# A change to a kernel

A Trainium2 kernel in Tile for eight cores. Each change is traced through the code before it is run; then its result is given, and at the end why.

## The inputs

From the reference program:

~~~python
kernel_name = 'mk_macaron_d1_jaxref_r8_aba1bb'
~~~

The reference program's inputs, by name, type and shape, before any split over the cores:

~~~text
L0_attn_x: bfloat16 [16, 256, 128]
L0_attn_w_q: bfloat16 [16, 128, 64]
L0_attn_w_k: bfloat16 [16, 128, 64]
L0_attn_w_v: bfloat16 [16, 128, 64]
L0_attn_w_o: bfloat16 [1024, 128]
L0_ffn_gate_weight: bfloat16 [8, 128]
L0_ffn_ln_gamma: bfloat16 [128]
L0_ffn_ln_beta: bfloat16 [128]
L0_ffn_wi: bfloat16 [8, 128, 512]
L0_ffn_wo: bfloat16 [8, 512, 128]
L0_ffn_conf_w1: bfloat16 [64, 128]
L0_ffn_conf_b1: bfloat16 [64]
L0_ffn_conf_w2: bfloat16 [1, 64]
L0_ffn_conf_b2: bfloat16 [1]
L0_ffn_comp_w: bfloat16 [1, 128]
L0_ffn_comp_b: bfloat16 [1]
~~~

## The kernel

This version passes the check below.

~~~python
import concourse.bass as bass
import concourse.tile as tile
from concourse import mybir
from concourse.libnrt import get_dma_mask_from_physical, logical_to_physical_core_id
from concourse.masks import make_identity
F32 = mybir.dt.float32
BF = mybir.dt.bfloat16
F16 = mybir.dt.float16
ALU = mybir.AluOpType
ACTF = mybir.ActivationFunctionType
AX = mybir.AxisListType
EPS = 1e-5
NE = 8
CAP = 256
NSLOT = 1024
LIM = 128
BIG = 16384.0
RLO, RHI = 1e-30, 1e30
I32 = mybir.dt.int32
ALL = [list(range(8))]
def input_shard_spec():
    return {"L0_attn_x": (("core_a", "core_b", "hbm"), None, None)}
def kernel(tc, ins, outs):
    nc = tc.nc
    ins = {k: v[tuple(slice(None) for _ in v.shape)] for k, v in ins.items()}
    outs = [o[tuple(slice(None) for _ in o.shape)] for o in outs]
    V, S, T, G = nc.vector, nc.scalar, nc.tensor, nc.gpsimd
    with (
        tc.sbuf_pool(name="cst", bufs=1) as cst,
        tc.sbuf_pool(name="wk", bufs=1) as wk,
        tc.sbuf_pool(name="rot", bufs=2) as rot,
        tc.psum_pool(name="pa", bufs=1) as pa,
        tc.psum_pool(name="pb", bufs=1) as pb,
        tc.manual_schedule(engines={mybir.EngineType.PE, mybir.EngineType.Activation, mybir.EngineType.DVE}),
    ):
        def psA(k, dtype=F32, w=1024):
            return pa.tile([128, w], dtype, name=f"psA{k}", tag=f"psA{k}", offset=4096 * k)
        def psE(k):
            return pa.tile([128, 512], F32, name=f"psE{k}", tag=f"psE{k}", offset=2048 * k)
        def psB(k, dtype=F32, w=512):
            return pb.tile([128, w], dtype, name=f"psB{k}", tag=f"psB{k}")
        X = wk.tile([128, 4, 128], BF, name="X")
        gw = cst.tile([10, 128], BF, name="gw")
        nc.sync.dma_start(out=X[:].rearrange("p (b r) h -> p b r h", b=2),
                          in_=ins["L0_attn_x"].rearrange("b (p r) h -> p b r h", r=2))
        nc.scalar.dma_start(out=gw[0:8, :], in_=ins["L0_ffn_gate_weight"])
        nc.scalar.dma_start(out=gw[8:9, :], in_=ins["L0_ffn_ln_gamma"].rearrange("(o h) -> o h", o=1))
        nc.sync.dma_start(out=gw[9:10, :], in_=ins["L0_ffn_ln_beta"].rearrange("(o h) -> o h", o=1))
        WI = cst.tile([128, NE, 512], BF, name="WI")
        WO = cst.tile([128, NE, 4, 128], BF, name="WO")
        nc.sync.dma_start(out=WI[:], in_=ins["L0_ffn_wi"].rearrange("e h i -> h e i"))
        nc.sync.dma_start(out=WO[:], in_=ins["L0_ffn_wo"].rearrange("e (p c) h -> p e c h", c=4))
        WQ = cst.tile([128, 16, 64], BF, name="WQ")
        WK = cst.tile([128, 16, 64], BF, name="WK")
        WV = cst.tile([128, 16, 64], BF, name="WV")
        WP = cst.tile([128, 8, 128], BF, name="WP")
        WIv = WI[:].rearrange("h e (i c) -> h e i c", c=4)
        S.preload_act_table_set("natural_log_exp_and_others")
        ones = cst.tile([128, 512], BF, name="ones")
        V.memset(ones[:], 1.0)
        eps1 = cst.tile([128, 1], F32, name="eps1")
        V.memset(eps1[:], EPS)
        eps2 = cst.tile([128, 1], F32, name="eps2")
        V.memset(eps2[:], EPS * EPS)
        pid = V.partition_id()
        idb = cst.tile([128, 128], BF, name="idb")
        make_identity(nc, idb[:])
        tie = cst.tile([128, NE], F32, name="tie")
        G.iota(tie[:], pattern=[[1, NE]], base=0, channel_multiplier=0, allow_small_or_imprecise_dtypes=True)
        us = cst.tile([128, 128], BF, name="us")
        G.affine_select(out=us[:], in_=ones[:, 0:128], pattern=[[1, 128]], compare_op=ALU.is_gt, fill=0.0,
                        base=0, channel_multiplier=-1)
        ui = cst.tile([128, 128], BF, name="ui")
        G.affine_select(out=ui[:], in_=ones[:, 0:128], pattern=[[1, 128]], compare_op=ALU.is_ge, fill=0.0,
                        base=0, channel_multiplier=-1)
        usb = cst.tile([128, 128], BF, name="usb")
        G.affine_select(out=usb[:], in_=us[:], pattern=[[1, 128]], compare_op=ALU.not_equal, fill=-BIG,
                        base=0, channel_multiplier=-1)
        c1 = cst.tile([128, 16], BF, name="c1")
        G.memset(c1[:], 1.0 / 128)
        bigc = cst.tile([128, 32], BF, name="bigc")
        G.memset(bigc[:], BIG / 128)
        ec = cst.tile([128, 2, 8], BF, name="ec")
        G.iota(ec[:], pattern=[[0, 2], [1, 8]], base=0, channel_multiplier=0, allow_small_or_imprecise_dtypes=True)
        class Moe:
            pass
        def warm(n, k, w=512):
            p = psB(k)
            for _ in range(n):
                T.matmul(p[:, 0:w], ones[:, 0:128], ones[:, 0:w], start=True, stop=True)
        def m_new(x, nm, banks=None):
            M = Moe()
            M.x, M.nm, M.bk = x, nm, banks
            for f in ("st", "mv", "r", "nb", "xn", "xnT", "mx", "oh", "base", "pl", "pr", "cnt", "rx", "pd"):
                setattr(M, f, {})
            M.rkd = []
            M.rkt = wk.tile([128, 4, 8], F32, name=nm + "rkt")
            M.gkt = wk.tile([128, 4], F32, name=nm + "gkt")
            M.slot = wk.tile([128, 4], F32, name=nm + "slot")
            M.dt = wk.tile([128, 4, 8], F32, name=nm + "dt")
            return M
        def tl(M, f, b, shape, dt=F32):
            if b in getattr(M, f):
                return getattr(M, f)[b]
            t = wk.tile(shape, dt, name=f"{M.nm}{f}{b}")
            getattr(M, f)[b] = t
            return t
        def m_stat(M, b, i):
            if i == 0:
                tl(M, "st", b, [128, 2, 6])
                tl(M, "mv", b, [128, 2, 2])
            V.bn_stats(out=M.st[b][:, i, :], in_=M.x[b][:, i, :])
            if i == 1:
                for k in range(2):
                    V.bn_aggr(out=M.mv[b][:, k, :], in_=M.st[b][:, k, :])
        def m_rs(M, b, two=True):
            a = wk.tile([128, 2], F32, name=f"{M.nm}a{b}")
            if two:
                S.activation(a[:], M.mv[b][:, :, 1], ACTF.Ln, scale=1.0 + EPS, bias=eps2[:])
            else:
                S.activation(a[:], M.mv[b][:, :, 1], ACTF.Ln, bias=eps1[:])
            S.activation(tl(M, "rx", b, [128, 2])[:], a[:], ACTF.Exp, scale=-0.5)
            if not two:
                M.r[b] = M.rx[b]
        def m_r1(M, b):
            a = wk.tile([128, 2], F32, name=f"{M.nm}a1{b}")
            S.activation(a[:], M.mv[b][:, :, 1], ACTF.Ln, bias=eps1[:])
            S.activation(tl(M, "r", b, [128, 2])[:], a[:], ACTF.Exp, scale=-0.5)
        def m_xn(M, b, engines):
            r, mv = M.rx[b], M.mv[b]
            xn = tl(M, "xn", b, [128, 2, 128], BF)
            if "S" in engines:
                nb = tl(M, "nb", b, [128, 2])
                V.scalar_tensor_tensor(out=nb[:], in0=mv[:, :, 0], scalar=-1.0, in1=r[:], op0=ALU.mult,
                                       op1=ALU.mult)
            for i in range(2):
                if engines[i] == "S":
                    S.activation(xn[:, i, :], M.x[b][:, i, :], ACTF.Identity, scale=r[:, i:i + 1],
                                 bias=nb[:, i:i + 1])
                else:
                    (V if engines[i] == "V" else G).tensor_scalar(
                        out=xn[:, i, :], in0=M.x[b][:, i, :], scalar1=mv[:, i, 0:1], scalar2=r[:, i:i + 1],
                        op0=ALU.subtract, op1=ALU.mult)
        def m_tr(M, b, k, on_act=False):
            pt = psB(k, BF, 1024)
            for i in range(2):
                T.transpose(pt[:, i * 128:(i + 1) * 128], M.xn[b][:, i, :], idb[:])
            xnT = tl(M, "xnT", b, [128, 256], BF)
            (S.copy if on_act else V.tensor_copy)(xnT[:], pt[:, 0:256])
        def mm(o, l, rr, st=False, last=False):
            T.matmul(o, l, rr, start=st, stop=last, skip_group_check=True)
        def m_logit(M, b, k):
            pl = M.pl[b] = psB(k)
            for i, g in enumerate((bh, bl)):
                mm(pl[:, 0:16], ones[:, 0:128], g[:].rearrange("p j e -> p (j e)"), st=i == 0)
            for i in range(2):
                for g in (gh, gl):
                    mm(pl[:, 8 * i:8 * i + 8], M.xnT[b][:, i * 128:(i + 1) * 128], g[:], last=g is gl)
        def b8(t2):
            return t2.unsqueeze(2).to_broadcast([128, 2, 8])
        def be(t8):
            return t8.unsqueeze(1).to_broadcast([128, 2, 8])
        def m_top(M, b):
            L = M.pl[b][:, 0:16].rearrange("p (j e) -> p j e", j=2)
            mx = tl(M, "mx", b, [128, 2])
            V.tensor_reduce(out=mx[:], in_=L, axis=AX.X, op=ALU.max)
            oh = tl(M, "oh", b, [128, 2, 8], BF)
            V.tensor_tensor(out=oh[:], in0=L, in1=b8(mx[:]), op=ALU.is_ge)
            d = M.dt[:, 2 * b:2 * b + 2, :]
            V.tensor_tensor(out=d, in0=L, in1=b8(mx[:]), op=ALU.subtract)
            S.activation(d, d, ACTF.Exp)
        def m_rank0(M, b, k):
            pr = M.pr[b] = psB(k)
            mm(pr[:, 0:32], ones[:, 0:128], bigc[:], st=True)
            mm(pr[:, 16:32].rearrange("p (j e) -> p j e", j=2), ones[:, 0:128], ec[:])
            mm(pr[:, 16:32], ones[:, 0:128], c1[:])
            if b == 1:
                for q in range(2):
                    mm(pr[:, 0:32].rearrange("p (g e) -> p g e", g=4), ones[:, 0:128],
                       M.oh[0][:, q, :].unsqueeze(1).to_broadcast([128, 4, 8]))
        def m_rank(M, b, k=None):
            pr = M.pr[b]
            oh = M.oh[b]
            both = pr[:, 0:32].rearrange("p (r j e) -> p r j e", r=2, j=2)
            mm(pr[:, 0:32].rearrange("p (r f) -> p r f", r=2), usb[:],
               oh[:].rearrange("p j e -> p (j e)").unsqueeze(1).to_broadcast([128, 2, 16]))
            mm(both[:, :, 0, :], us[:], be(oh[:, 1, :]))
            mm(both[:, :, 1, :], ui[:], be(oh[:, 0, :]), last=True)
            if b == 1:
                pc = psB(k)
                for q in range(4):
                    mm(pc[:, 0:8], ones[:, 0:128], M.oh[q // 2][:, q % 2, :], st=q == 0, last=q == 3)
                S.copy(tl(M, "cnt", 0, [128, 8])[:], pc[:, 0:8])
        def m_slot(M, b):
            pr = M.pr[b]
            m4 = wk.tile([128, 4], F32, name=f"{M.nm}sl{b}")
            V.tensor_reduce(out=m4[:], in_=pr[:, 0:32].rearrange("p (g e) -> p g e", g=4), axis=AX.X, op=ALU.min)
            if b == 1:
                M.over = wk.tile([128, 1], F32, name=M.nm + "ov")
                V.tensor_reduce(out=M.over[:], in_=M.cnt[0][:], axis=AX.X, op=ALU.max)
            V.scalar_tensor_tensor(out=M.slot[:, 2 * b:2 * b + 2], in0=m4[:, 0:2], scalar=float(LIM), in1=m4[:, 2:4],
                                   op0=ALU.is_lt, op1=ALU.mult)
            if b == 1:
                M.flag = wk.tile([128, 1], I32, name=M.nm + "flag")
                V.tensor_scalar(out=M.flag[:], in0=M.over[:], scalar1=float(LIM), scalar2=None, op0=ALU.is_gt)
                M.s16 = wk.tile([128, 4], F16, name=M.nm + "s16")
                V.tensor_copy(M.s16[:], M.slot[:])
        def m_rk(M, b):
            V.tensor_copy(M.rkt[:, 2 * b:2 * b + 2, :], M.pr[b][:, 0:16].rearrange("p (j e) -> p j e", j=2))
        def m_base(M, b):
            hr = wk.tile([128, 2, 2], F32, name=f"{M.nm}hr{b}")
            G.tensor_scalar(out=hr[:, 0, :], in0=M.r[b][:, 0:2], scalar1=0.5, scalar2=1.0, op0=ALU.mult, op1=ALU.add)
            G.tensor_tensor(out=hr[:, 1, :], in0=M.mv[b][:, :, 0], in1=M.r[b][:, 0:2], op=ALU.mult)
            G.tensor_scalar(out=hr[:, 1, :], in0=hr[:, 1, :], scalar1=-0.5, scalar2=None, op0=ALU.mult)
            base = tl(M, "base", b, [128, 2, 128])
            for i in range(2):
                G.tensor_scalar(out=base[:, i, :], in0=M.x[b][:, i, :], scalar1=hr[:, 0, i:i + 1],
                                scalar2=hr[:, 1, i:i + 1], op0=ALU.mult, op1=ALU.add)
        def m_dsel(M, hf, j, eng=V):
            eng.tensor_scalar(out=M.D[:, hf, j, :], in0=iota[:, hf * 512:(hf + 1) * 512],
                            scalar1=M.slot[:, j:j + 1], scalar2=None, op0=ALU.is_equal)
        def m_disp(M, hf, j):
            if j == 0:
                M.pd[hf] = psB(M.bk[hf])
            T.matmul(M.pd[hf][:], M.xn[j // 2][:, j % 2, :], M.D[:, hf, j, :], start=j == 0, stop=j == 3)
        def second(M):
            r2 = wk.tile([128, 4, 8], F32, name="o_r2", tag="o_r2")
            for b in range(2):
                rb = r2[:, 2 * b:2 * b + 2, :]
                V.tensor_scalar(out=rb, in0=M.rkt[:, 2 * b:2 * b + 2, :], scalar1=float(LIM - 1), scalar2=0.0, op0=ALU.subtract,
                                op1=ALU.max)
                V.tensor_tensor(out=rb, in0=rb, in1=M.oh[b][:], op=ALU.mult)
            with tc.For_i(0, NE, 1) as e:
                s2 = wk.tile([128, 4], F32, name="o_s2", tag="o_s2")
                V.tensor_copy(s2[:], r2[:, :, bass.ds(e, 1)].rearrange("p j o -> p (j o)"))
                D2 = wk.tile([128, 4, 128], BF, name="o_D2", tag="o_D2")
                p2 = psB(M.bk[2])
                c2 = psA(1, BF, 2048)
                for j in range(4):
                    V.tensor_scalar(out=D2[:, j, :], in0=iota[:, 0:128], scalar1=s2[:, j:j + 1], scalar2=None,
                                    op0=ALU.is_equal)
                    T.matmul(p2[:, 0:128], M.xn[j // 2][:, j % 2, :], D2[:, j, :], start=j == 0, stop=j == 3)
                for j in range(4):
                    T.transpose(c2[:, j * 128:(j + 1) * 128], D2[:, j, :], idb[:])
                C2 = wk.tile([128, 512], BF, name="o_C2", tag="o_C2")
                V.tensor_copy(C2[:], c2[:, 0:512])
                X2 = wk.tile([128, 128], BF, name="o_X2", tag="o_X2")
                V.tensor_scalar(out=X2[:], in0=p2[:, 0:128], scalar1=gam, scalar2=bet, op0=ALU.mult, op1=ALU.add)
                wi2 = wk.tile([128, 512], BF, name="o_wi", tag="o_wi")
                V.tensor_copy(wi2[:], WI[:, bass.ds(e, 1), :].rearrange("h o i -> h (o i)"))
                wo2 = wk.tile([128, 4, 128], BF, name="o_wo", tag="o_wo")
                V.tensor_copy(wo2[:], WO[:, bass.ds(e, 1), :, :].rearrange("p o c h -> p (o c) h"))
                wi2v = wi2[:].rearrange("h (i c) -> h i c", c=4)
                h2 = psA(0)
                for c in range(4):
                    T.matmul(h2[:, c * 128:(c + 1) * 128], wi2v[:, :, c], X2[:], start=True, stop=True)
                H2 = wk.tile([128, 4, 128], BF, name="o_H2", tag="o_H2")
                S.activation(H2[:].rearrange("p c t -> p (c t)"), h2[:, 0:512], ACTF.Gelu)
                o2 = p2[:, 128:256]
                for c in range(4):
                    T.matmul(o2, H2[:, c, :], wo2[:, c, :], start=c == 0, stop=c == 3)
                e2 = wk.tile([128, 128], BF, name="o_e2", tag="o_e2")
                V.tensor_copy(e2[:], o2)
                q2 = h2
                for j in range(4):
                    T.matmul(q2[:, j * 128:(j + 1) * 128], C2[:, j * 128:(j + 1) * 128], e2[:], start=True, stop=True)
                for j in range(4):
                    V.scalar_tensor_tensor(out=M.base[j // 2][:, j % 2, :], in0=q2[:, j * 128:(j + 1) * 128],
                                           scalar=M.gkt[:, j:j + 1], in1=M.base[j // 2][:, j % 2, :], op0=ALU.mult, op1=ALU.add)
        def m_alloc(M):
            M.D = wk.tile([128, 2, 4, 512], BF, name="D", tag="D")
            M.XT = [wk.tile([128, w], BF, name=f"XT{i}", tag=f"XT{i}") for i, w in enumerate((256, 256, 256, 256))]
            M.C = wk.tile([128, NE, 512], BF, name="C", tag="C")
        def m_main(M, emit, done, last=False):
            nm = M.nm
            D, XT, C = M.D, M.XT, M.C
            cnt = M.cnt[0]
            every = wk.tile([128, 8, 8], F32, name=nm + "every")
            with tc.collective(replica_groups=ALL, shared_outs=[every[:]], sems=1) as cc:
                (rs,) = cc.sems
                cc.remote_dma_broadcast_einops(every[:], cnt[:], remote_sem=rs, repeat="R p e -> S p R e")
                cc.wait_inc(rs, 16, acquire=[every[:]])
            S.preload_act_table(ACTF.Gelu)
            phs, eos, pos = {}, {}, {}
            sm = wk.tile([128, 4], F32, name=nm + "sm")
            off = wk.tile([128, 8], F32, name=nm + "off")
            em = wk.tile([128, 8, 8], F32, name=nm + "em")
            wt = wk.tile([128, 4], F32, name=nm + "wt")
            gr = wk.tile([128, 4, 8], F32, name=nm + "gr")
            def onehots(k):
                for e in (2 * k, 2 * k + 1):
                    V.tensor_scalar(out=C[:, e, :], in0=bc[:], scalar1=pidx[:, e:e + 1], scalar2=None, op0=ALU.is_equal)
            def gates(k):
                if k == 0:
                    V.tensor_reduce(out=sm[:], in_=M.dt[:], axis=AX.X, op=ALU.add)
                    V.tensor_tensor(out=em[:], in0=every[:].rearrange("p r e -> p e r"),
                                    in1=mask[:].unsqueeze(1).to_broadcast([128, 8, 8]), op=ALU.mult)
                elif k == 1:
                    V.reciprocal(wt[:], sm[:])
                    V.tensor_reduce(out=off[:], in_=em[:], axis=AX.X, op=ALU.add)
                elif k == 2:
                    V.tensor_tensor(out=gr[:], in0=M.rkt[:], in1=off[:].unsqueeze(1).to_broadcast([128, 4, 8]),
                                    op=ALU.add)
                    V.tensor_scalar(out=gr[:], in0=gr[:], scalar1=float(CAP), scalar2=0.5, op0=ALU.is_lt, op1=ALU.mult)
                else:
                    V.tensor_reduce(out=M.gkt[:], in_=gr[:], axis=AX.X, op=ALU.add)
                    V.tensor_tensor(out=M.gkt[:], in0=M.gkt[:], in1=wt[:], op=ALU.mult)
            def ffn1(e):
                ph = phs[e] = psE(e % 4)
                for c in range(4):
                    T.matmul(ph[:, c * 128:(c + 1) * 128], WIv[:, e, :, c], XT[e // 2][:, (e % 2) * 128:(e % 2 + 1) * 128],
                             start=True, stop=True)
                H = Hs[e] = rot.tile([128, 4, 128], BF, name="H", bufs=6)
                S.activation(H[:].rearrange("p c t -> p (c t)"), ph[:], ACTF.Gelu)
            Hs = {}
            def ffn2(e):
                if e % 2 == 0:
                    pos[e // 2] = psB(M.bk[2 + e // 2 % 2])
                po = pos[e // 2]
                for c in range(4):
                    T.matmul(po[:, (e % 2) * 128:(e % 2 + 1) * 128], Hs[e][:, c, :], WO[:, e, c, :],
                             start=c == 0, stop=c == 3)
            def evac(k):
                eo = eos[k] = rot.tile([128, 256], BF, name="eo", bufs=3)
                V.tensor_copy(eo[:], pos[k][:, 0:256])
            def disp(js, hf):
                js = [j for j in js if (hf, j) not in done]
                for j in js:
                    m_dsel(M, hf, j)
                return js
            for j in disp(range(4), 0):
                m_disp(M, 0, j)
            pbc = psB(M.bk[3], F16, 1024)
            for j in range(4):
                T.transpose(pbc[:, j * 128:(j + 1) * 128], M.s16[:, j:j + 1].to_broadcast([128, 128]), id16[:])
            bc = wk.tile([128, 512], F16, name=nm + "bc")
            for b in range(2):
                if b not in M.rkd:
                    m_rk(M, b)
            more = nc.values_load(M.flag[0:1, 0:1], min_val=0, max_val=1)
            def xt(k):
                S.activation(XT[k][:], M.pd[0][:, k * 256:(k + 1) * 256], ACTF.Identity, scale=gam, bias=bet)
            xt(0)
            for b in range(2):
                if b not in M.base:
                    m_base(M, b)
            with tc.If(more > 0):
                for k in range(4):
                    gates(k)
                second(M)
            js = disp(range(4), 1)
            for j in js[:2]:
                m_disp(M, 1, j)
            xt(1)
            ffn1(0)
            for j in js[2:]:
                m_disp(M, 1, j)
            ffn1(1)
            V.tensor_copy(bc[:], pbc[:, 0:512])
            onehots(0)
            for k in (2, 3):
                V.tensor_scalar(out=XT[k][:], in0=M.pd[1][:, (k - 2) * 256:(k - 1) * 256], scalar1=gam, scalar2=bet,
                                op0=ALU.mult, op1=ALU.add)
            ffn1(2)
            ffn1(3)
            onehots(1)
            ffn2(0)
            ffn1(4)
            ffn2(1)
            ffn1(5)
            evac(0)
            onehots(2)
            ffn2(2)
            ffn1(6)
            ffn2(3)
            ffn1(7)
            gates(0)
            evac(1)
            gates(1)
            onehots(3)
            pcs = [psB(M.bk[0]), psB(M.bk[1])]
            def comb(k, b):
                for i in range(2):
                    for a in range(2):
                        j = 2 * b + i
                        T.matmul(pcs[b][:, i * 128:(i + 1) * 128], C[:, 2 * k + a, j * 128:(j + 1) * 128],
                                 eos[k][:, a * 128:(a + 1) * 128], start=(k == 0 and a == 0 and i == 0),
                                 stop=(k == 3 and a == 1), skip_group_check=True)
            comb(0, 0)
            comb(0, 1)
            ffn2(4)
            ffn2(5)
            evac(2)
            gates(2)
            ffn2(6)
            ffn2(7)
            evac(3)
            gates(3)
            comb(1, 0)
            comb(1, 1)
            comb(2, 0)
            comb(3, 0)
            comb(2, 1)
            comb(3, 1)
            if not last:
                S.preload_act_table_set("natural_log_exp_and_others")
            for b in range(2):
                for i in range(2):
                    emit(2 * b + i, pcs[b][:, i * 128:(i + 1) * 128], M.gkt[:, 2 * b + i:2 * b + i + 1], M.base[b][:, i, :])
        M1 = m_new([X[:, 0:2, :], X[:, 2:4, :]], "m1", (1, 3, 2, 0))
        for j in range(4):
            m_stat(M1, j // 2, j % 2)
        pgw = psB(0, BF, 1024)
        T.transpose(pgw[:, 0:10], gw[:], idb[0:10, 0:10])
        gate10 = cst.tile([128, 10], F32, name="gate10")
        S.copy(gate10[:], pgw[:, 0:10])
        gate, gam, bet = gate10[:, 0:8], gate10[:, 8:9], gate10[:, 9:10]
        gg = cst.tile([128, 8], F32, name="gg")
        G.tensor_scalar(out=gg[:], in0=gate, scalar1=gam, scalar2=None, op0=ALU.mult)
        gh = cst.tile([128, 8], BF, name="gh")
        gl = cst.tile([128, 8], BF, name="gl")
        G.tensor_copy(gh[:], gg[:])
        G.tensor_tensor(out=gl[:], in0=gg[:], in1=gh[:], op=ALU.subtract)
        bg = cst.tile([128, 8], F32, name="bg")
        G.tensor_scalar(out=bg[:], in0=gate, scalar1=bet, scalar2=None, op0=ALU.mult)
        G.tensor_scalar(out=tie[:], in0=tie[:], scalar1=-(2.0 ** -24), scalar2=None, op0=ALU.mult)
        G.tensor_tensor(out=bg[:], in0=bg[:], in1=tie[:], op=ALU.add)
        bh = cst.tile([128, 2, 8], BF, name="bh")
        bl = cst.tile([128, 2, 8], BF, name="bl")
        bgb = bg[:].unsqueeze(1).to_broadcast([128, 2, 8])
        G.tensor_copy(bh[:], bgb)
        G.tensor_tensor(out=bl[:], in0=bgb, in1=bh[:], op=ALU.subtract)
        m_rs(M1, 0)
        m_rs(M1, 1)
        iota = cst.tile([128, NSLOT], F16, name="iota")
        G.iota(iota[:], pattern=[[1, NSLOT]], base=1, channel_multiplier=0, allow_small_or_imprecise_dtypes=True)
        id16 = cst.tile([128, 128], F16, name="id16")
        G.tensor_copy(id16[:], idb[:])
        pidx = cst.tile([128, NE], F32, name="pidx")
        G.iota(pidx[:], pattern=[[128, NE]], base=1, channel_multiplier=1, allow_small_or_imprecise_dtypes=True)
        mtab = cst.tile([128, 8, 8], F32, name="mtab")
        G.memset(mtab[:], 1.0)
        G.affine_select(out=mtab[:], in_=mtab[:], pattern=[[1, 8], [-1, 8]], compare_op=ALU.is_gt, fill=0.0,
                        base=0, channel_multiplier=0)
        vaug = wk.tile([128, 4, 16, 65], BF, name="vaug")
        G.memset(vaug[:, :, :, 64:65], 1.0)
        m_xn(M1, 0, "VS")
        m_xn(M1, 1, "VS")
        m_r1(M1, 0)
        m_r1(M1, 1)
        warm(4, 3)
        m_tr(M1, 0, 1)
        m_tr(M1, 1, 2)
        warm(1, 3)
        m_logit(M1, 0, 0)
        m_logit(M1, 1, 1)
        m_rank0(M1, 0, 3)
        m_top(M1, 0)
        m_top(M1, 1)
        warm(1, 2)
        m_rank(M1, 0)
        m_rank0(M1, 1, 2)
        m_rank(M1, 1, 0)
        warm(3, 1)
        mask = cst.tile([128, 8], F32, name="mask")
        V.tensor_copy(mask[:], mtab[:, bass.ds(pid, 1), :].rearrange("p a r -> p (a r)"))
        m_slot(M1, 0)
        m_rk(M1, 0)
        M1.rkd.append(0)
        m_slot(M1, 1)
        for w, src in ((WQ, ins["L0_attn_w_q"].rearrange("h d k -> d h k")),
                       (WK, ins["L0_attn_w_k"].rearrange("h d k -> d h k")),
                       (WV, ins["L0_attn_w_v"].rearrange("h d k -> d h k")),
                       (WP, ins["L0_attn_w_o"].rearrange("(c p) d -> p c d", p=128))):
            V.memset(w[0:1, 0, 0:1], 0.0)
            nc.sync.dma_start(out=w[:], in_=src)
        m_alloc(M1)
        x1 = [wk.tile([128, 2, 128], F32, name=f"x1{b}") for b in range(2)]
        A = m_new(x1, "at")
        def emit1(j, pcj, wkj, basej):
            b, i = divmod(j, 2)
            V.scalar_tensor_tensor(out=x1[b][:, i, :], in0=pcj, scalar=wkj, in1=basej, op0=ALU.mult, op1=ALU.add)
            if i == 1:
                if b == 1:
                    m_xn(A, 0, "VS")
                m_stat(A, b, 0)
                m_stat(A, b, 1)
                m_rs(A, b, two=False)
        m_main(M1, emit1, ())
        base2 = {}
        x2 = [wk.tile([128, 2, 128], F32, name=f"x2{b}") for b in range(2)]
        QK = wk.tile([128, 16, 512], BF, name="QK")
        wqf = WQ[:].rearrange("d h k -> d (h k)")
        wkf = WK[:].rearrange("d h k -> d (h k)")
        wvf = WV[:].rearrange("d h k -> d (h k)")
        def a_base(b):
            hr = wk.tile([128, 2, 2], F32, name=f"athr{b}")
            G.tensor_scalar(out=hr[:, 0, :], in0=A.r[b][:, 0:2], scalar1=1.0, scalar2=None, op0=ALU.add)
            G.tensor_tensor(out=hr[:, 1, :], in0=A.mv[b][:, :, 0], in1=A.r[b][:, 0:2], op=ALU.mult)
            G.tensor_scalar(out=hr[:, 1, :], in0=hr[:, 1, :], scalar1=-1.0, scalar2=None, op0=ALU.mult)
            bs = base2[b] = wk.tile([128, 2, 128], F32, name=f"base2{b}")
            for i in range(2):
                G.tensor_scalar(out=bs[:, i, :], in0=x1[b][:, i, :], scalar1=hr[:, 0, i:i + 1],
                                scalar2=hr[:, 1, i:i + 1], op0=ALU.mult, op1=ALU.add)
        def vproj(j, hf):
            p = psB(3)
            T.matmul(p[:], A.xnT[j // 2][:, (j % 2) * 128:(j % 2 + 1) * 128], wvf[:, hf * 512:(hf + 1) * 512],
                     start=True, stop=True)
            S.copy(vaug[:, j, hf * 8:(hf + 1) * 8, 0:64], p[:].rearrange("p (h k) -> p h k", h=8))
        def qkproj(u):
            b, hp = divmod(u, 8)
            p = psB(0 if u == 0 else 2)
            ps = (p, psB(1) if u == 0 else p)
            for i, w in enumerate((wqf, wkf)):
                T.matmul(ps[i][:, i * 256:(i + 1) * 256], w[:, hp * 128:(hp + 1) * 128], A.xnT[b][:], start=True,
                         stop=True)
            if u == 0:
                V.tensor_copy(QK[:, u, 0:256], ps[0][:, 0:256])
                S.copy(QK[:, u, 256:512], ps[1][:, 256:512])
            else:
                V.tensor_copy(QK[:, u, :], p[:])
        PTs, zns, zts, paccs = {}, {}, {}, {}
        rcs = wk.tile([128, 16, 4], F32, name="rcs")
        def score(u):
            ps = psA(u % 2)
            for mi in range(2):
                for a in range(2):
                    T.matmul(ps[:, a * 512 + mi * 256:a * 512 + mi * 256 + 256],
                             QK[64 * a:64 * a + 64, u, 256 + mi * 128:256 + mi * 128 + 128],
                             QK[64 * a:64 * a + 64, u, 0:256], start=True, stop=True)
            PT = PTs[u] = rot.tile([128, 2, 2, 256], BF, name="PT", bufs=3)
            S.activation(PT[:].rearrange("p a m q -> p (a m q)"), ps[:], ACTF.Exp, scale=0.125)
        def pv(u, mid=None):
            b, hp = divmod(u, 8)
            PT = PTs[u]
            pz = psB(u % 2)
            for qt in range(2):
                for a in range(2):
                    o = (qt * 2 + a) * 65
                    for mi in range(2):
                        T.matmul(pz[:, o:o + 65], PT[:, a, mi, qt * 128:(qt + 1) * 128],
                                 vaug[:, 2 * b + mi, 2 * hp + a, :], start=mi == 0, stop=mi == 1)
            pzv = pz[:, 0:260].rearrange("p (g k) -> p g k", g=4)
            rc = rcs[:, u, :]
            V.reciprocal(rc, pzv[:, :, 64])
            if mid:
                mid()
            if hp % 2 == 0:
                zns[u // 2] = rot.tile([128, 2, 256], BF, name="zn", bufs=3)
            V.tensor_tensor(out=zns[u // 2][:, :, (hp % 2) * 128:(hp % 2 + 1) * 128].rearrange(
                                "p q (a k) -> p q a k", a=2),
                            in0=pzv[:, :, 0:64].rearrange("p (q a) k -> p q a k", q=2),
                            in1=rc.rearrange("p (q a) -> p q a", q=2).unsqueeze(3).to_broadcast([128, 2, 2, 64]),
                            op=ALU.mult)
        def ztr(g, k, on_act=False):
            pzt = psB(k, BF, 1024)
            for qt in range(2):
                for c in range(2):
                    T.transpose(pzt[:, (qt * 2 + c) * 128:(qt * 2 + c + 1) * 128],
                                zns[g][:, qt, c * 128:(c + 1) * 128], idb[:])
            zT = zts[g] = rot.tile([128, 512], BF, name="zT", bufs=6)
            (S.copy if on_act else V.tensor_copy)(zT[:], pzt[:, 0:512])
        def zproj(g):
            b, k = divmod(g, 4)
            if k == 0:
                paccs[b] = psB(0 if b else 2)
            po = paccs[b]
            for qt in range(2):
                for c in range(2):
                    mm(po[:, qt * 128:(qt + 1) * 128], zts[g][:, (qt * 2 + c) * 128:(qt * 2 + c + 1) * 128],
                       WP[:, 2 * k + c, :], st=k == 0 and c == 0 and qt == 0, last=k == 3 and c == 1)
        M3 = m_new(x2, "m3", (0, 3, 2, 1))
        fin = [wk.tile([128, 7, 256], BF, name=f"fin{b}") for b in range(2)]
        def clear_fin(k):
            for f in fin:
                V.memset(f[0:1, k, 0:1], 0.0)
                G.memset(f[:, k, :], 0.0)
        def zout(b, *its):
            for i in its or range(2):
                V.tensor_tensor(out=x2[b][:, i, :], in0=paccs[b][:, i * 128:(i + 1) * 128], in1=base2[b][:, i, :],
                                op=ALU.add)
        def attn_max():
            QKF = QK[:].rearrange("p u t -> p (u t)")
            VF = vaug[:].rearrange("p j h k -> p j (h k)")
            Z2 = wk.tile([128, 4, 1024], BF, name="g_Z")
            with tc.For_i(0, 8, 1) as hp:
                qk = wk.tile([128, 2, 512], BF, name="g_q", tag="g_q")
                vd = wk.tile([128, 4, 130], BF, name="g_v", tag="g_v")
                for b in range(2):
                    V.tensor_copy(qk[:, b, :], QKF[:, bass.ds(hp * 512 + b * 4096, 512)])
                V.tensor_copy(vd[:], VF[:, :, bass.ds(hp * 130, 130)])
                for b in range(2):
                    for a in range(2):
                        for qt in range(2):
                            p = slice(64 * a, 64 * a + 64)
                            ps = psB(2)
                            T.matmul(ps[:, 0:256], qk[p, b, qt * 128:qt * 128 + 128],
                                     qk[p, b, 256:512], start=True, stop=True)
                            nm = wk.tile([128, 1], F32, name="g_nm", tag="g_nm")
                            V.tensor_reduce(out=nm[:], in_=ps[:, 0:256], axis=AX.X, op=ALU.max)
                            V.tensor_scalar(out=nm[:], in0=nm[:], scalar1=-0.125, scalar2=None, op0=ALU.mult)
                            P = wk.tile([128, 256], BF, name="g_P", tag="g_P")
                            S.activation(P[:], ps[:, 0:256], ACTF.Exp, scale=0.125, bias=nm[:])
                            pt = psB(3, BF, 1024)
                            for mi in range(2):
                                T.transpose(pt[:, mi * 128:(mi + 1) * 128], P[:, mi * 128:(mi + 1) * 128], idb[:])
                            PT = wk.tile([128, 256], BF, name="g_PT", tag="g_PT")
                            V.tensor_copy(PT[:], pt[:, 0:256])
                            pz = psB(0)
                            for mi in range(2):
                                T.matmul(pz[:, 0:65], PT[:, mi * 128:(mi + 1) * 128],
                                         vd[:, 2 * b + mi, a * 65:a * 65 + 65],
                                         start=mi == 0, stop=mi == 1)
                            rc = wk.tile([128, 1], F32, name="g_rc", tag="g_rc")
                            V.reciprocal(rc[:], pz[:, 64:65])
                            V.tensor_scalar(out=Z2[:, 2 * b + qt, bass.ds(hp * 128 + a * 64, 64)],
                                            in0=pz[:, 0:64], scalar1=rc[:], scalar2=None, op0=ALU.mult)
            for j in range(4):
                zt = wk.tile([128, 1024], BF, name="g_zt", tag="g_zt")
                pt = psB(3, BF, 1024)
                for c in range(8):
                    T.transpose(pt[:, c * 128:(c + 1) * 128], Z2[:, j, c * 128:(c + 1) * 128], idb[:])
                V.tensor_copy(zt[:], pt[:])
                po = psB(0)
                for c in range(8):
                    T.matmul(po[:, 0:128], zt[:, c * 128:(c + 1) * 128], WP[:, c, :], start=c == 0, stop=c == 7)
                V.tensor_tensor(out=x2[j // 2][:, j % 2, :], in0=po[:, 0:128], in1=base2[j // 2][:, j % 2, :], op=ALU.add)
        m_xn(A, 1, "GG")
        warm(8, 0)
        m_tr(A, 0, 2)
        warm(1, 3)
        qkproj(0)
        vproj(0, 0)
        qkproj(1)
        score(0)
        vproj(1, 0)
        qkproj(2)
        a_base(0)
        a_base(1)
        mids = {1: (0, 1), 3: (1, 1), 5: (2, 0), 7: (3, 0), 9: (2, 1), 11: (3, 1)}
        todo = {
            2: [lambda: clear_fin(0), lambda: clear_fin(1)],
            4: [lambda: clear_fin(2)],
            5: [lambda: clear_fin(3)],
            6: [lambda: clear_fin(4)],
            7: [lambda: clear_fin(5)],
            8: [lambda: clear_fin(6)],
            13: [lambda: zproj(0), lambda: zproj(1)],
            14: [lambda: zproj(2), lambda: zproj(3)],
            15: [lambda: m_alloc(M3)],
        }
        for u in range(16):
            if u + 1 < 16:
                score(u + 1)
            if u in mids:
                vproj(*mids[u])
            def mid():
                if u >= 4 and u % 2 == 0:
                    ztr((u - 4) // 2, 3)
                if u == 2:
                    m_tr(A, 1, 3)
                if u + 3 < 16:
                    qkproj(u + 3)
                if u == 15:
                    zout(0, 0)
            if u > 0:
                pv(u - 1, mid)
            else:
                mid()
            for f in todo.get(u, ()):
                f()
        inr = wk.tile([128, 64], BF, name="inr")
        aflag = wk.tile([128, 1], I32, name="aflag")
        def in_range(k):
            rcf = rcs[:].rearrange("p u g -> p (u g)")
            if k == 0:
                return V.tensor_scalar(out=inr[:], in0=rcf, scalar1=RLO, scalar2=None, op0=ALU.is_ge)
            V.scalar_tensor_tensor(out=inr[:], in0=rcf, scalar=RHI, in1=inr[:], op0=ALU.is_le, op1=ALU.mult)
        pv(15, lambda: zout(0, 1))
        ztr(6, 3, True)
        in_range(0)
        m_stat(M3, 0, 0)
        in_range(1)
        m_stat(M3, 0, 1)
        m_rs(M3, 0)
        zproj(4)
        ztr(7, 3)
        zproj(5)
        pok = psB(1)
        T.matmul(pok[:, 0:64], ones[:, 0:128], inr[:], start=True, stop=True)
        lowest = wk.tile([128, 1], F32, name="lowest")
        V.tensor_reduce(out=lowest[:], in_=pok[:, 0:64], axis=AX.X, op=ALU.min)
        m_xn(M3, 0, "VG")
        V.tensor_scalar(out=aflag[:], in0=lowest[:], scalar1=127.5, scalar2=None, op0=ALU.is_lt)
        m_r1(M3, 0)
        m_base(M3, 0)
        zproj(6)
        zproj(7)
        zout(1)
        m_tr(M3, 0, 2, True)
        warm(4, 1)
        m_stat(M3, 1, 0)
        m_stat(M3, 1, 1)
        m_rs(M3, 1)
        unsafe = nc.values_load(aflag[0:1, 0:1], min_val=0, max_val=1)
        with tc.If(unsafe > 0):
            attn_max()
            for b in range(2):
                m_stat(M3, b, 0)
                m_stat(M3, b, 1)
                m_rs(M3, b)
            m_xn(M3, 0, "SG")
            m_tr(M3, 0, 2)
            m_r1(M3, 0)
            m_base(M3, 0)
        m_logit(M3, 0, 2)
        m_rank0(M3, 0, 3)
        m_xn(M3, 1, "VS")
        m_top(M3, 0)
        warm(1, 0)
        m_tr(M3, 1, 1)
        m_rank(M3, 0)
        m_r1(M3, 1)
        warm(1, 0)
        m_rank0(M3, 1, 2)
        m_slot(M3, 0)
        m_logit(M3, 1, 1)
        warm(2, 0)
        m_top(M3, 1)
        m_dsel(M3, 0, 0)
        m_rank(M3, 1, 1)
        m_disp(M3, 0, 0)
        warm(2, 1)
        m_slot(M3, 1)
        m_dsel(M3, 0, 1)
        m_disp(M3, 0, 1)
        x3 = [wk.tile([128, 2, 128], BF, name=f"x3{b}") for b in range(2)]
        def emit3(j, pcj, wkj, basej):
            V.scalar_tensor_tensor(out=x3[j // 2][:, j % 2, :], in0=pcj, scalar=wkj, in1=basej, op0=ALU.mult, op1=ALU.add)
        m_main(M3, emit3, ((0, 0), (0, 1)), last=True)
        o = outs[0].rearrange("(r b) (p a) h -> p r b (a h)", b=2, a=2)
        with tc.collective(replica_groups=ALL, shared_outs=[fin[0][:], fin[1][:]], sems=2) as cc:
            for arm in tc.SwitchCoreId([mybir.EngineType.Pool], n=128):
                rank = arm.logical % 8
                phys = [logical_to_physical_core_id(arm.logical - rank + q) for q in range(8)]
                masks = [get_dma_mask_from_physical(phys[q], phys[0]) for q in range(8)]
                if rank:
                    for b in range(2):
                        cc.remote_dma(fin[b][:, rank - 1, :], x3[b][:].rearrange("p j h -> p (j h)"),
                                      remote_sem=cc.sems[b], pid=phys[0] % 8, routing_id=arm.pa.rid,
                                      dma_engine_mask=masks[rank])
                else:
                    cc.wait_entry_barrier(synchronizes=[fin[0][:], fin[1][:]])
                    for b in range(2):
                        cc.wait_inc(cc.sems[b], sum(bin(m).count("1") for m in masks[1:]), acquire=[fin[b][:]])
        for b in range(2):
            nc.scalar.dma_start(out=o[:, 0, b], in_=x3[b][:].rearrange("p a h -> p (a h)"))
        for b in range(2):
            nc.sync.dma_start(out=o[:, 1:8, b], in_=fin[b][:])
~~~

## The check

Each version is built for the chip and then run in the instruction-level simulator with its race detector on. The run must end, and the outputs must be finite and agree with the reference within bounds. A version can fail by a data race, a semaphore race, a deadlock, NaN or inf, wrong values, a read of memory that it has not written, or a refusal by the build. The simulator fills memory that was never written with NaN and refuses most reads of bytes that still belong to an earlier tile. Tile gives a tile its slot at its first write; tiles of one tag take their slots in the order in which the code first writes them, while other ready work may be reordered; a deadlock over slots is found when the kernel is built.

## Change 1, to the kernel above

~~~diff
--- before.py
+++ after.py
@@ -76,9 +76,9 @@
         usb = cst.tile([128, 128], BF, name="usb")
         G.affine_select(out=usb[:], in_=us[:], pattern=[[1, 128]], compare_op=ALU.not_equal, fill=-BIG,
                         base=0, channel_multiplier=-1)
-        c1 = cst.tile([128, 16], BF, name="c1")
+        c1 = cst.tile([128, 32], BF, name="c1")
         G.memset(c1[:], 1.0 / 128)
-        bigc = cst.tile([128, 32], BF, name="bigc")
+        bigc = cst.tile([128, 64], BF, name="bigc")
         G.memset(bigc[:], BIG / 128)
         ec = cst.tile([128, 2, 8], BF, name="ec")
         G.iota(ec[:], pattern=[[0, 2], [1, 8]], base=0, channel_multiplier=0, allow_small_or_imprecise_dtypes=True)
@@ -91,12 +91,15 @@
         def m_new(x, nm, banks=None):
             M = Moe()
             M.x, M.nm, M.bk = x, nm, banks
-            for f in ("st", "mv", "r", "nb", "xn", "xnT", "mx", "oh", "base", "pl", "pr", "cnt", "rx", "pd"):
+            for f in ("st", "mv", "r", "nb", "xn", "xnT", "mx", "base", "pl", "pr", "cnt", "rx", "pd"):
                 setattr(M, f, {})
             M.rkd = []
+            M.flag = None
             M.rkt = wk.tile([128, 4, 8], F32, name=nm + "rkt")
             M.gkt = wk.tile([128, 4], F32, name=nm + "gkt")
             M.slot = wk.tile([128, 4], F32, name=nm + "slot")
+            M.oht = wk.tile([128, 4, 8], BF, name=nm + "oh")
+            M.oh = [M.oht[:, 0:2, :], M.oht[:, 2:4, :]]
             M.dt = wk.tile([128, 4, 8], F32, name=nm + "dt")
             return M
         def tl(M, f, b, shape, dt=F32):
@@ -164,16 +167,16 @@
             L = M.pl[b][:, 0:16].rearrange("p (j e) -> p j e", j=2)
             mx = tl(M, "mx", b, [128, 2])
             V.tensor_reduce(out=mx[:], in_=L, axis=AX.X, op=ALU.max)
-            oh = tl(M, "oh", b, [128, 2, 8], BF)
-            V.tensor_tensor(out=oh[:], in0=L, in1=b8(mx[:]), op=ALU.is_ge)
+            oh = M.oh[b]
+            V.tensor_tensor(out=oh, in0=L, in1=b8(mx[:]), op=ALU.is_ge)
             d = M.dt[:, 2 * b:2 * b + 2, :]
             V.tensor_tensor(out=d, in0=L, in1=b8(mx[:]), op=ALU.subtract)
             S.activation(d, d, ACTF.Exp)
         def m_rank0(M, b, k):
             pr = M.pr[b] = psB(k)
-            mm(pr[:, 0:32], ones[:, 0:128], bigc[:], st=True)
+            mm(pr[:, 0:32], ones[:, 0:128], bigc[:, 0:32], st=True)
             mm(pr[:, 16:32].rearrange("p (j e) -> p j e", j=2), ones[:, 0:128], ec[:])
-            mm(pr[:, 16:32], ones[:, 0:128], c1[:])
+            mm(pr[:, 16:32], ones[:, 0:128], c1[:, 0:16])
             if b == 1:
                 for q in range(2):
                     mm(pr[:, 0:32].rearrange("p (g e) -> p g e", g=4), ones[:, 0:128],
@@ -183,14 +186,11 @@
             oh = M.oh[b]
             both = pr[:, 0:32].rearrange("p (r j e) -> p r j e", r=2, j=2)
             mm(pr[:, 0:32].rearrange("p (r f) -> p r f", r=2), usb[:],
-               oh[:].rearrange("p j e -> p (j e)").unsqueeze(1).to_broadcast([128, 2, 16]))
+               oh.rearrange("p j e -> p (j e)").unsqueeze(1).to_broadcast([128, 2, 16]))
             mm(both[:, :, 0, :], us[:], be(oh[:, 1, :]))
             mm(both[:, :, 1, :], ui[:], be(oh[:, 0, :]), last=True)
             if b == 1:
-                pc = psB(k)
-                for q in range(4):
-                    mm(pc[:, 0:8], ones[:, 0:128], M.oh[q // 2][:, q % 2, :], st=q == 0, last=q == 3)
-                S.copy(tl(M, "cnt", 0, [128, 8])[:], pc[:, 0:8])
+                m_count(M, k)
         def m_slot(M, b):
             pr = M.pr[b]
             m4 = wk.tile([128, 4], F32, name=f"{M.nm}sl{b}")
@@ -201,10 +201,60 @@
             V.scalar_tensor_tensor(out=M.slot[:, 2 * b:2 * b + 2], in0=m4[:, 0:2], scalar=float(LIM), in1=m4[:, 2:4],
                                    op0=ALU.is_lt, op1=ALU.mult)
             if b == 1:
+                m_flag(M)
+                M.s16 = wk.tile([128, 4], F16, name=M.nm + "s16")
+                V.tensor_copy(M.s16[:], M.slot[:])
+        def m_count(M, k):
+            pc = psB(k)
+            for q in range(4):
+                mm(pc[:, 0:8], ones[:, 0:128], M.oht[:, q, :], st=q == 0, last=q == 3)
+            S.copy(tl(M, "cnt", 0, [128, 8])[:], pc[:, 0:8])
+        def m_gate2(M, kl, kr, kc):
+            pl = psB(kl)
+            for i, g in enumerate((bh, bl)):
+                mm(pl[:, 0:32].rearrange("p (g e) -> p g e", g=4), ones[:, 0:128],
+                   g[:, 0, :].unsqueeze(1).to_broadcast([128, 4, 8]), st=i == 0)
+            for j in range(4):
+                for g in (gh, gl):
+                    mm(pl[:, 8 * j:8 * j + 8], M.xnT[j // 2][:, (j % 2) * 128:(j % 2 + 1) * 128], g[:], last=g is gl)
+            pr = psB(kr)
+            mm(pr[:, 0:64], ones[:, 0:128], bigc[:], st=True)
+            mm(pr[:, 32:64].rearrange("p (g e) -> p g e", g=4), ones[:, 0:128],
+               ec[:, 0, :].unsqueeze(1).to_broadcast([128, 4, 8]))
+            mm(pr[:, 32:64], ones[:, 0:128], c1[:])
+            L = pl[:, 0:32].rearrange("p (j e) -> p j e", j=4)
+            mx = wk.tile([128, 4], F32, name=M.nm + "mx")
+            V.tensor_reduce(out=mx[:], in_=L, axis=AX.X, op=ALU.max)
+            mxb = mx[:].unsqueeze(2).to_broadcast([128, 4, 8])
+            V.tensor_tensor(out=M.oht[:], in0=L, in1=mxb, op=ALU.is_ge)
+            V.tensor_tensor(out=M.dt[:], in0=L, in1=mxb, op=ALU.subtract)
+            S.activation(M.dt[:], M.dt[:], ACTF.Exp)
+            warm(1, kc)
+            R = pr[:, 0:64].rearrange("p (r b j e) -> p r b j e", r=2, b=2, j=2)
+            O = M.oht[:].rearrange("p (b j) e -> p b j e", b=2)
+            mm(pr[:, 0:64].rearrange("p (r f) -> p r f", r=2), usb[:],
+               M.oht[:].rearrange("p j e -> p (j e)").unsqueeze(1).to_broadcast([128, 2, 32]))
+            for b in range(2):
+                mm(R[:, :, b, 0, :], us[:], be(O[:, b, 1, :]))
+                mm(R[:, :, b, 1, :], ui[:], be(O[:, b, 0, :]))
+            for r in range(2):
+                for q in range(2):
+                    mm(R[:, r, 1, :, :], ones[:, 0:128], be(O[:, 0, q, :]), last=r == q == 1)
+            m_count(M, kc)
+            m8 = wk.tile([128, 8], F32, name=M.nm + "m8")
+            V.tensor_reduce(out=m8[:], in_=pr[:, 0:64].rearrange("p (g e) -> p g e", g=8), axis=AX.X, op=ALU.min)
+            M.over = wk.tile([128, 1], F32, name=M.nm + "ov")
+            V.tensor_copy(M.rkt[:], pr[:, 0:32].rearrange("p (j e) -> p j e", j=4))
+            V.scalar_tensor_tensor(out=M.slot[:], in0=m8[:, 0:4], scalar=float(LIM), in1=m8[:, 4:8],
+                                   op0=ALU.is_lt, op1=ALU.mult)
+            V.tensor_reduce(out=M.over[:], in_=M.cnt[0][:], axis=AX.X, op=ALU.max)
+            M.s16 = wk.tile([128, 4], F16, name=M.nm + "s16")
+            V.tensor_copy(M.s16[:], M.slot[:])
+            M.rkd = [0, 1]
+        def m_flag(M):
+            if M.flag is None:
                 M.flag = wk.tile([128, 1], I32, name=M.nm + "flag")
                 V.tensor_scalar(out=M.flag[:], in0=M.over[:], scalar1=float(LIM), scalar2=None, op0=ALU.is_gt)
-                M.s16 = wk.tile([128, 4], F16, name=M.nm + "s16")
-                V.tensor_copy(M.s16[:], M.slot[:])
         def m_rk(M, b):
             V.tensor_copy(M.rkt[:, 2 * b:2 * b + 2, :], M.pr[b][:, 0:16].rearrange("p (j e) -> p j e", j=2))
         def m_base(M, b):
@@ -229,7 +279,7 @@
                 rb = r2[:, 2 * b:2 * b + 2, :]
                 V.tensor_scalar(out=rb, in0=M.rkt[:, 2 * b:2 * b + 2, :], scalar1=float(LIM - 1), scalar2=0.0, op0=ALU.subtract,
                                 op1=ALU.max)
-                V.tensor_tensor(out=rb, in0=rb, in1=M.oh[b][:], op=ALU.mult)
+                V.tensor_tensor(out=rb, in0=rb, in1=M.oh[b], op=ALU.mult)
             with tc.For_i(0, NE, 1) as e:
                 s2 = wk.tile([128, 4], F32, name="o_s2", tag="o_s2")
                 V.tensor_copy(s2[:], r2[:, :, bass.ds(e, 1)].rearrange("p j o -> p (j o)"))
@@ -337,6 +387,7 @@
             for b in range(2):
                 if b not in M.rkd:
                     m_rk(M, b)
+            m_flag(M)
             more = nc.values_load(M.flag[0:1, 0:1], min_val=0, max_val=1)
             def xt(k):
                 S.activation(XT[k][:], M.pd[0][:, k * 256:(k + 1) * 256], ACTF.Identity, scale=gam, bias=bet)
@@ -374,10 +425,9 @@
             ffn1(6)
             ffn2(3)
             ffn1(7)
+            evac(1)
             gates(0)
-            evac(1)
             gates(1)
-            onehots(3)
             pcs = [psB(M.bk[0]), psB(M.bk[1])]
             def comb(k, b):
                 for i in range(2):
@@ -386,22 +436,20 @@
                         T.matmul(pcs[b][:, i * 128:(i + 1) * 128], C[:, 2 * k + a, j * 128:(j + 1) * 128],
                                  eos[k][:, a * 128:(a + 1) * 128], start=(k == 0 and a == 0 and i == 0),
                                  stop=(k == 3 and a == 1), skip_group_check=True)
-            comb(0, 0)
-            comb(0, 1)
             ffn2(4)
             ffn2(5)
             evac(2)
-            gates(2)
+            onehots(3)
+            comb(0, 0)
             ffn2(6)
             ffn2(7)
             evac(3)
+            gates(2)
             gates(3)
-            comb(1, 0)
-            comb(1, 1)
-            comb(2, 0)
-            comb(3, 0)
-            comb(2, 1)
-            comb(3, 1)
+            for b in range(2):
+                for k in range(4):
+                    if b or k:
+                        comb(k, b)
             if not last:
                 S.preload_act_table_set("natural_log_exp_and_others")
             for b in range(2):
@@ -410,6 +458,7 @@
         M1 = m_new([X[:, 0:2, :], X[:, 2:4, :]], "m1", (1, 3, 2, 0))
         for j in range(4):
             m_stat(M1, j // 2, j % 2)
+        warm(6, 3)
         pgw = psB(0, BF, 1024)
         T.transpose(pgw[:, 0:10], gw[:], idb[0:10, 0:10])
         gate10 = cst.tile([128, 10], F32, name="gate10")
@@ -444,30 +493,17 @@
                         base=0, channel_multiplier=0)
         vaug = wk.tile([128, 4, 16, 65], BF, name="vaug")
         G.memset(vaug[:, :, :, 64:65], 1.0)
-        m_xn(M1, 0, "VS")
-        m_xn(M1, 1, "VS")
+        m_xn(M1, 0, "VV")
+        m_xn(M1, 1, "VV")
         m_r1(M1, 0)
         m_r1(M1, 1)
-        warm(4, 3)
+        warm(3, 3)
         m_tr(M1, 0, 1)
         m_tr(M1, 1, 2)
-        warm(1, 3)
-        m_logit(M1, 0, 0)
-        m_logit(M1, 1, 1)
-        m_rank0(M1, 0, 3)
-        m_top(M1, 0)
-        m_top(M1, 1)
-        warm(1, 2)
-        m_rank(M1, 0)
-        m_rank0(M1, 1, 2)
-        m_rank(M1, 1, 0)
-        warm(3, 1)
         mask = cst.tile([128, 8], F32, name="mask")
         V.tensor_copy(mask[:], mtab[:, bass.ds(pid, 1), :].rearrange("p a r -> p (a r)"))
-        m_slot(M1, 0)
-        m_rk(M1, 0)
-        M1.rkd.append(0)
-        m_slot(M1, 1)
+        m_gate2(M1, 0, 3, 2)
+        warm(2, 1)
         for w, src in ((WQ, ins["L0_attn_w_q"].rearrange("h d k -> d h k")),
                        (WK, ins["L0_attn_w_k"].rearrange("h d k -> d h k")),
                        (WV, ins["L0_attn_w_v"].rearrange("h d k -> d h k")),
@@ -482,7 +518,7 @@
             V.scalar_tensor_tensor(out=x1[b][:, i, :], in0=pcj, scalar=wkj, in1=basej, op0=ALU.mult, op1=ALU.add)
             if i == 1:
                 if b == 1:
-                    m_xn(A, 0, "VS")
+                    m_xn(A, 0, "VV")
                 m_stat(A, b, 0)
                 m_stat(A, b, 1)
                 m_rs(A, b, two=False)
~~~

### Trace

1. Hunks in order.
- `c1` widens to [128, 32] and `bigc` to [128, 64], BF.
- `m_new` drops the "oh" dict, sets `M.flag = None`, and adds tile `M.oht` [128, 4, 8] with two slices in the list `M.oh`.
- `m_top`, `m_rank0`, `m_rank` and `second` use those slices; `bigc` and `c1` are sliced to their old widths.
- The counting code moves into `m_count`, the flag into `m_flag`. New `m_gate2` does both halves of the routing with `pl`, `pr` and a count bank.
- `m_main`: a call of `m_flag`; `evac(1)` goes before `gates(0)`; `onehots(3)` moves after `evac(2)`; `comb(0, 0)` moves after `onehots(3)`; `comb(0, 1)` moves into the final loop; `gates(2)` moves after `evac(3)`.
- M1 prologue: `warm(6, 3)`, `m_xn` with "VV", and `m_gate2(M1, 0, 3, 2)` in place of the split routing.
- `emit1` uses "VV" for A.

2. `M.oh` slices. Does every user accept an AP instead of a tile? `m_top` writes `out=oh`; `m_rank` uses `oh.rearrange(...)` and `oh[:, 1, :]`; `m_rank0` uses `M.oh[0][:, q, :]`; `second` uses `in1=M.oh[b]`. All are AP operations. M1 writes `M.oht[:]` whole in `m_gate2`; M3 writes both halves through `m_top` before `m_rank(M3, 1, 1)` counts. No unwritten read here.

3. `m_gate2` shapes. `pl[:, 0:32]` as (4, 8) receives `g[:, 0, :]` broadcast to [128, 4, 8]. The first matmul has `st=i == 0`, covering columns 0..31, and later matmuls add onto set bits. `pr[:, 0:64]` opens with 64-wide `bigc`, columns 32:64 then gain 128 times the expert numbers and 32-wide `c1` (1/128, contracted over 128 partitions, gives 1). `R` is (r, b, j, e) = 2·2·2·8 = 64. `R[:, :, b, 0, :]` is [128, 2, 8], matching `be(O[:, b, 1, :])`; `R[:, r, 1, :, :]` is [128, 2, 8], matching `be(O[:, 0, q, :])`. Half 1 thus gets both one-hots of half 0, as `m_rank0` with b == 1 did. The min over e gives m8 columns 0:4 as rank and 4:8 as slot, the same expression as in `m_slot`. The values agree.

4. PSUM tags in the prologue. `pgw` is psB0 and is read by `S.copy` before `pl` takes psB0. `warm(3, 3)` precedes `pr` in psB3. `m_tr(M1, 1, 2)` is copied out by DVE before `warm(1, kc)` takes psB2, and `m_count` takes psB2 after that. In each case the last reader stands earlier in the code than the next tile's first write. There is no cycle among these banks.

5. "VV" in `m_xn`: the `nb` tile is skipped and no "S" branch reads it. For A, `A.rx[0]` comes from `m_rs(A, 0, two=False)` at j = 1, before `m_xn(A, 0, "VV")` at j = 3. For M3, "SG" inside the If still builds `nb` itself. These reads all have writers.

6. `m_flag`: for M1 it runs in `m_main` before `values_load`, after `M.over` was written. For M3, `m_slot(M3, 1)` made it already, and `if M.flag is None` skips the second build. `M1.rkd = [0, 1]` skips `m_rk`, whose `M.pr[b]` M1 no longer has; `rkt` was copied from `pr[:, 0:32]`. Closed.

7. PSUM in the tail of `m_main`. For M1, bk = (1, 3, 2, 0). pos[0] takes psB2, pos[1] psB0, pos[2] psB2 at `ffn2(4)` after `evac(0)`, and pos[3] psB0 at `ffn2(6)` after `evac(1)`. pcs take psB1 and psB3, whose `pd` tiles were read by `xt` and by the XT[2], XT[3] writes earlier. The start flag still falls on the first matmul of each bank: `comb(0, 0)` for pcs[0], `comb(0, 1)` for pcs[1]. The column-128 group of i = 1 finds clear bits and overwrites. The accumulation stays sound if the order can run.

8. The `eo` slots. The line is `eo = eos[k] = rot.tile([128, 256], BF, name="eo", bufs=3)`. Four tiles are made per `m_main`, with three slots. In M1: evac(0) takes slot 0, evac(1) slot 1, evac(2) slot 2. evac(3) needs a slot back, and the first candidate is that of eos[0], which is free only after all its readers. Who reads eos[0]? `comb(0, 0)` and `comb(0, 1)`. In the earlier code both stood before `ffn2(4)`, ahead of evac(3). Where do they stand now?

9. New code order from `ffn2(4)`: ffn2(4), ffn2(5), evac(2), onehots(3), comb(0, 0), ffn2(6), ffn2(7), evac(3), gates(2), gates(3), then the loop. The loop by hand: b = 0, k = 0 is skipped by `if b or k`; then comb(1, 0), comb(2, 0), comb(3, 0); then b = 1: comb(0, 1), comb(1, 1), comb(2, 1), comb(3, 1). So the last reader of eos[0] is comb(0, 1), the fourth comb of the loop, written after evac(3).

10. Can another slot open sooner? eos[1] is read by comb(1, 0) and comb(1, 1), eos[2] by comb(2, 0) and comb(2, 1). The b = 1 halves all come after comb(0, 1). So no slot comes free before comb(0, 1) has run.

11. Following the waits. DVE: `V.tensor_copy(eo[:], pos[3][:, 0:256])` waits for the end of comb(0, 1). PE: comb(0, 1) stands behind comb(3, 0), and `manual_schedule` names PE, Activation and DVE, so these keep code order. comb(3, 0) reads `eos[3][:, a * 128:(a + 1) * 128]`, which evac(3) writes. Thus evac(3) waits for comb(0, 1), comb(0, 1) for comb(3, 0), and comb(3, 0) for evac(3). The cycle is closed and has no dependence on data or timing.

12. Would `H` slots do the same? Hs has 8 tiles over bufs=6; H[6] needs H[0], whose reader ffn2(0) stands before ffn1(6), and H[7] needs H[1], read by ffn2(1) before ffn1(7). No cycle there.

13. Weighing. The merged routing, the flag and the PSUM reuse hold up. The reordered combine leaves three `eo` slots for four tiles all alive until half 1 is combined, a circular wait certain on every schedule, already in M1's `m_main`. The build's slot allocation should report it before any value is computed. The forecast is a deadlock.

Verdict before the run: it deadlocks (chance of passing: 3 in 100).

### Result

The version deadlocked.

~~~text
concourse.bass_interp.DeadlockException: Deadlock detected!
Tile eo_575 (needed by I-576, InstTensorCopy from kernel.py::375) is waiting for a slot of tag 'eo' (without tag= or offset=, a tile's tag is its name) of pool 'rot' (bufs=3); all of that tag's slots are held by eo_514, eo_541, eo_558.
If the tiles on a line above must be live at the same time, raise bufs= for their tag or give some of them another tag.
Core 0, ins I-577, InstTensorTensor from kernel.py::352 deadlocked waiting for instruction I-576, InstTensorCopy from kernel.py::375 to start in instruction I-577
Core 0, ins I-578, InstTensorScalarPtr from kernel.py::354 deadlocked waiting for instruction I-577, InstTensorTensor from kernel.py::352 to complete in instruction I-578
Core 0, ins I-579, InstTensorReduce from kernel.py::356 deadlocked waiting for instruction I-578, InstTensorScalarPtr from kernel.py::354 to complete in instruction I-579
Core 0, ins I-580, InstTensorTensor from kernel.py::357 deadlocked waiting for instruction I-579, InstTensorReduce from kernel.py::356 to complete in instruction I-580
Core 0, ins I-589, InstMatmult from kernel.py::436 deadlocked waiting for instruction I-576, InstTensorCopy from kernel.py::375 to complete in instruction I-589
Core 0, ins I-590, InstMatmult from kernel.py::436 deadlocked waiting for instruction I-576, InstTensorCopy from kernel.py::375 to complete in instruction I-590
Core 0, ins I-590, InstMatmult from kernel.py::436 deadlocked waiting for instruction I-589, InstMatmult from kernel.py::436 to start in instruction I-590
Core 0, ins I-591, InstMatmult from kernel.py::436 deadlocked waiting for instruction I-590, InstMatmult from kernel.py::436 to start in instruction I-591
Core 0, ins I-592, InstMatmult from kernel.py::436 deadlocked waiting for instructio
~~~

## Trying a fix

Steps 8 to 11 found this fault: eo_575 is eos[3], I-576 is evac(3), the holders eo_514, eo_541 and eo_558 are eos[0] to eos[2], and I-589 opens comb(3, 0). The repair must supply a fourth slot; moving comb(0, 1) back would undo the new order.

~~~diff
--- before.py
+++ after.py
@@ -372,5 +372,5 @@
                              start=c == 0, stop=c == 3)
             def evac(k):
-                eo = eos[k] = rot.tile([128, 256], BF, name="eo", bufs=3)
+                eo = eos[k] = rot.tile([128, 256], BF, name="eo", bufs=4)
                 V.tensor_copy(eo[:], pos[k][:, 0:256])
             def disp(js, hf):
~~~

Four slots hold the four tiles of one m_main, so evac(3) waits for no comb of its own call to free a slot. In the second call each slot's last reader stands earlier on PE. The extra slot costs 256 × 2 = 512 bytes per partition, small beside the space that the large tiles leave. A fault in m_gate2 that the deadlock hid is the main remaining risk; its shapes, banks and values hold on a recount. Chance of passing: 92 in 100.

The patched version passed the check.

The run confirms that a fourth slot removes the circular wait and that no second fault stood behind it in this check; the patched version was not run on a chip. The patch cures the fault and keeps the new combine order. It gives up 512 bytes per partition. Moving `comb(0, 1)` before `evac(3)` is another place to mend, at the price of part of that order, so the "must" in the text before the patch is too strong, and that move would not undo the whole new order.

## Why change 1 failed

A slot of a tag is free again only after the last use of the tile in it. When a tile waits for a slot, at least one of the held slots must come free without waiting for that tile; here the last readers of all three stand behind `comb(3, 0)`, which reads the waiting tile, on an engine that keeps code order. The message shows the wait and the holders, "waiting for a slot of tag 'eo'"; that a tile's release depends on all its accesses is Tile's rule; the code order comes from `manual_schedule`. Before the change, both combines of k = 0 stood ahead of `ffn2(4)`, and this protected `bufs=3`.

On a chip. The build stops while the instructions are being ordered, so no program exists and nothing reaches a chip.

The trace in hindsight. Steps 8 to 11 decided it, and they hold. The message shows the holders, the waiter and the matmuls that wait for it; that the release waits for comb(0, 1) is read from the code.

The run of the patched version bears out steps 2 to 7: the merged routing, the flag and the PSUM reuse pass the check together, though no run tested any of them alone. Step 13 places the wait in M1's `m_main`. The message does not name the call, but M1's comes first and has the same tail.

To carry over. When a change moves the last reader of a rotating tile later, recount the tiles of that tag that are live at once against `bufs=`, and where there are more tiles than slots, check that at least one held slot's release does not wait for the tile that needs the slot, for instance by standing behind a reader of it on an in-order engine. Not every release has to pass: in the kernel before the change the last reader of eos[2], `comb(2, 1)`, stands behind `comb(3, 0)`, and the slot of eos[0] is enough.
